# A change to a kernel

A Trainium2 kernel in raw Bass. Each change is traced through the code before it is run; then its result is given, and at the end why.

## The inputs

The reference program's inputs, by name, type and shape:

~~~text
L0_attn_X: float32 [1, 4096, 256]
L0_attn_Wq: float32 [256, 256]
L0_attn_bq: float32 [256]
L0_attn_Wk: float32 [256, 256]
L0_attn_bk: float32 [256]
L0_attn_Wv: float32 [256, 256]
L0_attn_bv: float32 [256]
L0_ffn_wqkv: float32 [2, 256, 1536]
L0_ffn_q_scale: float32 [2, 64]
L0_ffn_k_scale: float32 [2, 64]
L0_ffn_wo: float32 [2, 512, 256]
L0_ffn_ln_g: float32 [2, 256]
L0_ffn_ln_b: float32 [2, 256]
L0_ffn_w1: float32 [2, 256, 1364]
L0_ffn_b1: float32 [2, 1364]
L0_ffn_w2: float32 [2, 682, 256]
L0_ffn_b2: float32 [2, 256]
L0_c: float32 [1, 256]
L0_wmod: float32 [256, 1536]
L1_attn_W_Q: float32 [256, 256]
L1_attn_W_K: float32 [256, 256]
L1_attn_W_V: float32 [256, 256]
L1_attn_W_O: float32 [256, 256]
L1_ffn_gate_w: float32 [256, 8]
L1_ffn_w1: float32 [8, 256, 1024]
L1_ffn_w2: float32 [8, 1024, 256]
L1_c: float32 [1, 256]
L1_wmod: float32 [256, 1536]
~~~

## The kernel

This version passes the check below. Parts that the changes do not touch are left out, as marked.

~~~python
import math
from contextlib import ExitStack, contextmanager
import numpy as np
import concourse.bass as bass
from concourse import mybir
F32 = mybir.dt.float32
F16 = mybir.dt.float16
BF16 = mybir.dt.bfloat16
I32 = mybir.dt.int32
U32 = mybir.dt.uint32
ACT = mybir.ActivationFunctionType
ALU = mybir.AluOpType
AX = mybir.AxisListType
P = 128
N = 4096
D = 256
KD = D // P
TILES = N // P
CHUNK = 512
TPC = CHUNK // P
# ... lines 21 to 23 left out
DEPTH, HEADS, DH, WINDOW = 2, 8, 64, 128
INNER = HEADS * DH
# ... lines 26 to 34 left out
def need(eng, sem, n):
    eng.wait_ge(sem, n + CREDIT)
def credit(eng, *sems):
    for sem in sems:
        eng.sem_inc(sem, CREDIT)
# ... lines 40 to 42 left out
def stage(nc, name, *names):
    with ExitStack() as ctx:
        sems = [ctx.enter_context(nc.semaphore(f"{name}_{n}")) for n in names]
        with nc.Block() as block:
            yield block, dict(zip(names, sems))
        numbers = [sem.num for sem in sems]
        nc.all_engine_barrier(sems_to_clear=range(min(numbers), max(numbers) + 1))
# ... lines 50 to 53 left out
def ahead_in_pairs(eng, count, first, second, slots=2):
# ... lines 55 to 72 left out
STATISTICS = "six", "moments", "var", "rstd"
def statistics_buffers(nc, ctx, name):
    b = Memory()
    b.half_gap = ctx.enter_context(nc.sbuf_tensor(f"{name}_half_gap", [P, TILES], F32))
    b.var = ctx.enter_context(nc.sbuf_tensor(f"{name}_var", [P, TILES], F32))
# ... lines 78 to 103 left out
def modulation_buffers(nc, ctx, name):
    def sb(part, shape):
        return ctx.enter_context(nc.sbuf_tensor(f"{name}_{part}", shape, F32))
# ... lines 107 to 215 left out
def attention0_projections(nc, m, a):
    with ExitStack() as ctx:
        def sb(name, shape, dt=F32):
            return ctx.enter_context(nc.sbuf_tensor(f"a0_{name}", shape, dt))
# ... lines 220 to 223 left out
        normed = sb("normed", [P, 2, TPC, D])
        ht = sb("ht", [P, 2, KD, CHUNK])
        v = sb("v_whole", [P, 2, 2, D])
        with stage(nc, "a0", "w_in", "normed", "turned", "ht", "mm", "high", "ev", "v", "v_high", "v_low") as (block, s):
# ... lines 228 to 236 left out
            def _(dve):
                credit(dve, s["normed"], s["ev"], s["v"])
                def norm(c, u):
                    need(dve, s["turned"], KD * (c - 1))
                    for j in range(TPC):
                        t = c * TPC + j
                        n = dve.tensor_scalar(normed[:, u, j:j + 1, :], m.x[:, bass.ts(t, 1), :], m.mean[:, bass.ts(t, 1)],
                                              m.rstd[:, bass.ts(t, 1)], ALU.subtract, ALU.mult)
                    n.then_inc(s["normed"], 1)
# ... lines 246 to 261 left out
                def high(c, u):
                    act.wait_ge(s["w_in"], 16 * LOADS)
                    for n in range(2 * KD):
                        need(act, s["mm"], 6 * c + n + 1)
                        to, b = (m.qt, bcol["q"]) if n < KD else (m.kt, bcol["k"])
                        act.activation(to[:, n % KD, 0, bass.ts(c, CHUNK)], m.ps[:, 2 + n, :], ACT.Identity,
                                       bias=b[:, n % KD:n % KD + 1]).then_inc(s["high"], 1)
                    for b in range(2):
                        need(act, s["v"], 2 * c + b + 1)
                        act.copy(m.v[:, bass.ts(c * 2 + b, 2), 0:D], v[:, b, :, :]).then_inc(s["v_high"], 1)
# ... lines 272 to 323 left out
        self.layer, self.to, self.at, self.width, self.loads = layer, to, at, width, loads
PIECE = 3 * D
def weight_pieces(m):
    pieces = []
    for layer in range(DEPTH):
# ... lines 329 to 354 left out
        tiles, rows = MLP_TILES // 2, MLP_TILES // 2 * P
# ... lines 356 to 360 left out
def attention0(nc, m, f):
    Q = 2 * P
    KEY_PAIRS = N // Q
    STEPS = N // Q * KEY_PAIRS
    LESS, SOFT, LOW, WEIGH, DONE, STATS = 19, 20, 21, 23, 24, 28
    RING, PARTS, SCORE_BANKS = 24, 4, 3
# ... lines 367 to 371 left out
    with ExitStack() as ctx:
        def sb(name, shape, dt=F32):
            return ctx.enter_context(nc.sbuf_tensor(f"s0_{name}", shape, dt))
        ring = sb("ring", [P, RING, 2, Q])
        parts = sb("parts", [P, PARTS, 2, 2, Q], F16)
# ... lines 377 to 383 left out
        add = sb("add", [P, 2, D])
        whole = sb("whole", [P, PIECE])
        split = sb("split", [P, 2, PIECE], F16)
        pieces = weight_pieces(m)
        with stage(nc, "s0", "w_whole", "w_scaled", "w_high", "w_low", "w_free", "w_out", "ones", "scored", "copied", "max", "merged", "turned", "top", "lowered", "diagonal", "spread", "shift", "less", "exp", "high", "low", "pv",
# ... lines 389 to 410 left out
            def _(sp):
                for n, piece in enumerate(pieces):
                    after(sp, s["w_free"], n)
                    load_piece(sp, f, n, piece.layer, whole, s["w_whole"])
                    if n:
                        before = pieces[n - 1]
# ... lines 417 to 423 left out
            def _(pe):
# ... lines 425 to 445 left out
                def weigh(n):
# ... lines 447 to 450 left out
                    for u in range(2):
                        out = m.ps[:, OUT + 2 * (b % 2) + u, :]
                        for t in range(2):
                            high, low = (parts[:, n % PARTS, part, t, u * P:(u + 1) * P] for part in range(2))
                            first, end = k == 0 and t == 0, k == KEY_PAIRS - 1 and t == 1
# ... lines 456 to 470 left out
            def _(act):
                def copy(n):
                    act.wait_ge(s["scored"], n + 1)
                    after(act, s["low"], n - RING + 1)
                    act.copy(ring[:, n % RING, :, :].rearrange("p t q -> p (t q)"), m.ps[:, n % SCORE_BANKS, :]).then_inc(s["copied"], 1)
# ... lines 476 to 560 left out
QUARTER = P // 4
# ... lines 562 to 567 left out
def transformer_input(nc, m, f, next_c, next_wmod):
    NEG = -1e30
    FIRST, SLOTS = TPC, 3
    GATES_AFTER = 6
    with ExitStack() as ctx:
        normed = ctx.enter_context(nc.sbuf_tensor("y0_normed", [P, SLOTS, TPC, D], F32))
        minus = ctx.enter_context(nc.sbuf_tensor("y0_minus", [P, TILES], F32))
# ... lines 575 to 577 left out
        rows = ctx.enter_context(nc.sbuf_tensor("y0_rows", [P, 4, D], F32))
        with stage(nc, "y0", "table_in", "attention_in", "zeroed", "selected", "spread", "minus", "normed", "scaled", "y", "rows_out", *MODULATION, *STATISTICS) as (block, s):
            parts = slice(0, FIRST), slice(FIRST, TILES)
# ... lines 581 to 613 left out
                    dve.scalar_tensor_tensor(minus[:, part], m.mean[:, part], -1.0, m.rstd[:, part], ALU.mult, ALU.mult).then_inc(s["minus"], 1)
# ... lines 615 to 647 left out
ROW_STATISTICS = "moments", "half", "shifted", "sums", "var", "rstd", "back"
EARLY_TILES = 24
ROW_PARTS = (0, EARLY_TILES), (EARLY_TILES, TILES)
def half_rows_on_vector(dve, m, s, n):
    part = slice(*ROW_PARTS[n])
    gap, mean2, sq = m.gap[:, :, part], m.mean2[:, :, part], m.sq[:, :, part]
    even, odd = m.y_six[:, :, part, 1], m.y_six[:, :, part, 4]
    dve.tensor_tensor(gap, even, odd, ALU.subtract).then_inc(s["moments"], 1)
    dve.tensor_tensor(mean2, even, odd, ALU.add).then_inc(s["moments"], 1)
    dve.tensor_tensor(sq, m.y_six[:, :, part, 2], m.y_six[:, :, part, 5], ALU.add).then_inc(s["moments"], 1)
    dve.wait_ge(s["moments"], 3)
    dve.tensor_scalar(mean2, mean2, 0.5, None, ALU.mult).then_inc(s["moments"], 1)
    dve.scalar_tensor_tensor(gap, gap, P / 4.0, gap, ALU.mult, ALU.mult).then_inc(s["moments"], 1)
    dve.wait_ge(s["moments"], 5)
    dve.tensor_tensor(sq, sq, gap, ALU.add).then_inc(s["half"], 1)
def move_down(sp, m, s, n):
    first, last = ROW_PARTS[n]
# ... lines 665 to 669 left out
def rows_on_vector(dve, m, s, n):
    part = slice(*ROW_PARTS[n])
    first, second, gap = m.mean2[:, 0, part], m.moved[:, 0, part], m.gap[:, 0, part]
# ... lines 673 to 688 left out
def move_up(sp, m, s, n):
    first, last = ROW_PARTS[n]
# ... lines 691 to 708 left out
def local_attention(nc, m, b, f, layer):
# ... lines 710 to 714 left out
    RING, SLOTS, EDGE = 6, 3, 16
# ... lines 716 to 722 left out
    with ExitStack() as ctx:
        def sb(name, shape, dt=F32):
            return ctx.enter_context(nc.sbuf_tensor(f"la{layer}_{name}", shape, dt))
# ... lines 726 to 736 left out
        parts = sb("parts", [P, 2, 2, 2, INNER], F16)
# ... lines 738 to 748 left out
        def exists(w):
            return 0 <= w < TILES
# ... lines 751 to 760 left out
        with stage(nc, f"la{layer}", "mlp_in", "six", *ROW_STATISTICS, "consts", "y_high", "y_low", "y_even", "y_odd", "edge", "qk_mm", "v_mm", "table_even", "table_odd", "cs", "squares", "summed", "ss", "rnorm",
                   "rot", "added", "qk", "high", "low", "q_even", "q_odd", "k_even", "k_odd", "q_next", "k_before", "found", "top", "shift", "shift_t", "rows_even", "rows_odd",
                   "score", "exp", "v", "pv", "recip", "o", "ot_high", "ot_low", "proj", "y") as (block, s):
            y_in, q_in, k_in, rows_in, table_in = ((s[f"{n}_even"], s[f"{n}_odd"]) for n in ("y", "q", "k", "rows", "table"))
# ... lines 765 to 823 left out
            def _(pool):
# ... lines 825 to 831 left out
                pool.tensor_copy(gain_rot[:, :, 1, :], gain[:, :, 0, :]).then_inc(s["consts"], 1)
                pool.wait_ge(s["consts"], 1)
                def normalise(w):
                    pool.wait_ge(s["rnorm"], w + 1)
                    pool.wait_ge(s["added"], w + 1)
                    whole = straight[:, w % 2, :].rearrange("p (h d) -> p h d", d=DH)
# ... lines 838 to 850 left out
                def edge(w):
# ... lines 852 to 854 left out
                    pool.tensor_copy(yt[:, :, 1, EDGE - 1:EDGE], yt[:, :, 1, last:last + 1]).then_inc(s["edge"], 1)
# ... lines 856 to 882 left out
            def _(pe):
                pe.wait_ge(s["consts"], 1)
                def find(w, r):
# ... lines 886 to 890 left out
                    first = 0 if w else 1
# ... lines 892 to 898 left out
                def score(w, r):
# ... lines 900 to 906 left out
                    for b in range(blocks):
                        for h in range(2):
                            out = m.ps[:, SCORE + h, :].rearrange("p (g b q) -> p g b q", g=2, b=2)[:, :, b, :]
                            first = head(r, h, 0)
# ... lines 911 to 937 left out
                def weigh(w, r):
# ... lines 939 to 942 left out
                    for part in range(3):
                        for i, (key, b) in enumerate(blocks):
                            for h in range(2):
                                for g in range(2):
                                    to = (2 * h + g) * QUARTER
                                    col = (2 * (2 * r + g) + h) * DH + part * QUARTER
                                    by = ones[:, :] if part == 2 else v[:, key % SLOTS, col:col + QUARTER]
# ... lines 950 to 981 left out
            def _(act):
# ... lines 983 to 1005 left out
                def high(w):
                    act.wait_ge(s["qk"], w + 1)
                    landed(act, q_in, w - 2)
                    landed(act, k_in, w - 2)
                    act.copy(parts[:, w % 2, :, 0, :], straight[:, w % 2, :].rearrange("p (n e) -> p n e", n=2)).then_inc(s["high"], 1)
# ... lines 1011 to 1018 left out
                def high_y(w):
                    landed(act, y_in, w - 2)
                    act.copy(y_parts[:, w % 2, 0, :], m.y[:, w, :]).then_inc(s["y_high"], 1)
# ... lines 1022 to 1042 left out
            def _(dve):
                dve.wait_ge(s["consts"], 1)
                def find(w, r):
                    dve.wait_ge(s["found"], ROUNDS * w + r + 1)
                    after(dve, s["top"], ROUNDS * w + r)
                    first = 0 if w else P
                    for g in range(2):
                        for h in range(2):
                            n = head(r, h, g)
                            t = dve.tensor_tensor_reduce(masked[:, h, g, first:2 * P], m.ps[:, FOUND + h, g * 2 * P + first:(g + 1) * 2 * P], near[:, first:2 * P],
# ... lines 1053 to 1058 left out
                def low(w):
                    dve.wait_ge(s["high"], w + 1)
                    dve.tensor_tensor(parts[:, w % 2, :, 1, :], straight[:, w % 2, :].rearrange("p (n e) -> p n e", n=2), parts[:, w % 2, :, 0, :],
                                      ALU.subtract).then_inc(s["low"], 1)
                def rotate(w):
# ... lines 1064 to 1070 left out
                    cos, sin = (cs[:, w % 2, n, :].rearrange("p (b d) -> p b d", b=2).unsqueeze(2) for n in range(2))
                    dve.tensor_tensor(to, qk, cos.broadcast_to([P, 2, HEADS, DH]), ALU.mult)
                    for half in range(2):
                        here, there = slice(half * HALF, (half + 1) * HALF), slice((1 - half) * HALF, (2 - half) * HALF)
                        t = dve.tensor_tensor(to_crossed[:, :, :, here], qk[:, :, :, there],
                                              sin[:, :, :, here].broadcast_to([P, 2, HEADS, HALF]), ALU.mult)
# ... lines 1077 to 1082 left out
                def divide(w, r):
# ... lines 1084 to 1087 left out
                    dve.tensor_tensor(o[:, r, :].rearrange("p (d q) -> p d q", d=2), m.ps[:, OUT, 0:2 * P].rearrange("p (d q) -> p d q", d=2),
                                      rtotal[:, :].unsqueeze(1).broadcast_to([P, 2, P]), ALU.mult).then_inc(s["o"], 1)
# ... lines 1090 to 1098 left out
                def step(i):
# ... lines 1100 to 1118 left out
                    if i == HALF_ROWS:
                        dve.wait_ge(s["six"], EARLY_TILES)
                        half_rows_on_vector(dve, m, s, 0)
# ... lines 1122 to 1124 left out
                dve.wait_ge(s["mlp_in"], 16 * MLP_LOADS)
                dve.tensor_scalar(b.b1_scaled[:, :], b.b1[:, 0, :], WEIGHT_SCALE, None, ALU.mult)
def gated_mlp(nc, m, b, a, layer, masks):
    SCALE = MLP_SCALE
    TERMS = (0, 0), (0, 1), (1, 0)
    ET = MLP_TILES
# ... lines 1131 to 1137 stand in the diff
    low_rest = slice(REST_AT, REST_AT + REST)
    def gate_rows(e):
        return low_rest if e == ET - 1 else slice(0, P)
    last = layer == DEPTH - 1
    with ExitStack() as ctx:
        def sb(name, shape, dt=F32):
            return ctx.enter_context(nc.sbuf_tensor(f"gm{layer}_{name}", shape, dt))
        normed = sb("normed", [P, 2, TPC, D])
        parts = sb("parts", [P, 2, TPC, 2, D], F16)
        ht = sb("ht", [P, 2, 2, KD, EDGE + CHUNK], F16)
        before = sb("before", [P, 1])
        lng_row, lnb_row = sb("lng_row", [P, D]), sb("lnb_row", [P, D])
        gelu = sb("gelu", [P, 2, CHUNK])
        hid_whole = sb("hid_whole", [P, 2, CHUNK])
        hid = sb("hid", [P, 2, 2, ET, CHUNK], F16)
        w2_flat = sb("w2", [P, 2, MLP_W2], F16)
# ... lines 1154 to 1160 stand in the diff
                    step(k * 2, 0)
                    step(k * 2 + 1, 1)
                step(CHUNKS - 2, 0)
                step(CHUNKS - 1, 1)
            def exists(c):
                return not isinstance(c, int) or c < CHUNKS
            x_sems = {n: s[f"x_{n}"] for n in STATISTICS}
            @block.sync
            def _(sp):
                for to, name in ((lng_row, "ln_g"), (lnb_row, "ln_b")):
                    sp.dma_start(to[:, :], layer_of(a[name], layer).rearrange("o d -> (o d)").partition_broadcast(P)).then_inc(s["rows_in"], 16)
                w2_split = layer_of(m.w2_split, layer).rearrange("o p s e -> (o p) s e")
                full = (ET - 1) * D
                sp.dma_start(w2_flat[:, :, 0:full], w2_split[:, :, 0:full]).then_inc(s["w2_in"], 16)
                sp.dma_start(w2_flat[:, 1, full:], w2_split[:, 1, full:]).then_inc(s["w2_in"], 16)
                for to in (0, REST_AT):
# ... lines 1177 to 1188 stand in the diff
                move_down(sp, m, s, 1)
                if not last:
                    load_attention(sp, m, a, layer + 1, s["next_in"])
                move_up(sp, m, s, 1)
                for c in range(1, CHUNKS):
                    turn(c)
                if not last:
                    sp.wait_ge(s["next_in"], 16 * ATTENTION_LOADS)
                sp.wait_ge(s["back"], 32)
            @block.gpsimd
            def _(pool):
# ... lines 1200 to 1206 stand in the diff
                    need(pool, s["ht"], 16 * TPC * (c + 1))
# ... lines 1208 to 1218 stand in the diff
                        edge(c, u)
                    if exists(c + 2):
                        gain(c + 2, u)
                pool.wait_ge(s["rows_in"], 32)
                gain(1, 1)
                rows_on_gpsimd(pool, m, s, 1)
                for c in range(CHUNKS):
                    step(c, c % 2)
                if last:
                    attention1_constants(pool, masks, s["consts"])
# ... lines 1229 to 1251 stand in the diff
                        to = hid[low_rest, u, 0, e, :] if e == ET - 1 else hid[:, u, 1, e, :]
                        dve.scalar_tensor_tensor(to, hid_whole[rows, e % 2, :], 1 / SCALE, hid[rows, u, 0, e, :],
                                                 ALU.mult, ALU.subtract).then_inc(s["hid"], 1)
                    need(dve, s["out"], TPC * (c - 1))
                    for e in range(ET):
                        need(dve, s["a_mm"], ET * c + e + 1)
                        need(dve, s["gelu"], ET * c + e + 1)
                        need(dve, s["hid"], ET * c + e - 2 + 1)
                        rows = slice(0, sizes[e])
                        dve.scalar_tensor_tensor(hid_whole[rows, e % 2, :], m.ps[rows, 2 * (e % RING), :], b.b1_scaled[rows, e:e + 1],
                                                 gelu[rows, e % 2, :], ALU.add, ALU.mult).then_inc(s["hid_whole"], 1)
                        if e:
# ... lines 1264 to 1274 stand in the diff
                    dve.tensor_tensor(y, y, m.modb[:, 5:6, :].broadcast_to([P, TPC, D]), ALU.mult).then_inc(s["weighted"], 1)
                def add(c):
                    dve.wait_ge(s["weighted"], c + 1)
                    x, y = m.x[:, c * TPC:(c + 1) * TPC, :], m.y[:, c * TPC:(c + 1) * TPC, :]
                    dve.tensor_tensor(x, x, y, ALU.add).then_inc(s["x"], 1)
                def moments(c):
# ... lines 1281 to 1293 left out
                def last_chunk(c):
                    need(dve, s["b2"], c + 1)
                    for j in range(TPC):
# ... lines 1297 to 1301 left out
                        dve.tensor_tensor(y, y, m.modb[:, 5, :], ALU.mult).then_inc(s["weighted"], 1)
                        dve.wait_ge(s["weighted"], c + j + 1)
# ... lines 1304 to 1310 left out
                        need(dve, s["out"], TPC * c + j + 1)
                        y = m.y[:, bass.ts(c * TPC + j, 1), :]
                        dve.scalar_tensor_tensor(y, m.ps[:, 6 + j % 2:7 + j % 2, 0:D], 1 / SCALE, y, ALU.mult, ALU.add).then_inc(s["y"], 1)
                        if between:
                            between(j)
                def step(c, u):
# ... lines 1317 to 1334 stand in the diff
                    run(step, dve.Fori)
                else:
                    for c in range(CHUNKS):
                        if c + 1 < CHUNKS:
                            gate(c, c % 2)
                            residual(c, add_to_x(c - 1) if c else None)
                        else:
                            gate(c, c % 2, add_to_x(c - 1))
                            last_chunk(c)
                        if c == EARLY_CHUNKS:
                            statistics_of_part(dve, m, after, x_sems, 0)
# ... lines 1346 to 1362 stand in the diff
                        need(act, s["hid_whole"], ET * c + e + 1)
                        rows = slice(0, sizes[e])
                        act.activation(hid[rows, u, 0, e, :], hid_whole[rows, e % 2, :], ACT.Copy, scale=1 / SCALE).then_inc(s["hid_high"], 1)
                    for e in range(ET):
                        need(act, s["g_mm"], ET * c + e + 1)
                        need(act, s["hid_whole"], ET * c + e - 2 + 1)
                        rows = slice(0, sizes[e])
                        act.activation(gelu[rows, e % 2, :], m.ps[gate_rows(e), 2 * (e % RING) + 1, :], ACT.Gelu, bias=b.b1[gate_rows(e), 1, e:e + 1],
                                       scale=1 / SCALE).then_inc(s["gelu"], 1)
                        if e:
                            hid_high(e - 1)
# ... lines 1374 to 1380 stand in the diff
            def _(pe):
                credit(pe, s["a_mm"], s["g_mm"], s["out"])
                def up_rest(c, u, e):
                    need(pe, s["gelu"], ET * c + e - RING + 1)
                    need(pe, s["hid_whole"], ET * c + e - RING + 1)
                    terms = [(k, p, q) for k in range(KD) for p, q in TERMS]
                    for i, (k, p, q) in enumerate(terms):
                        for part, made in ((1, s["g_mm"]), (0, s["a_mm"])):
# ... lines 1389 to 1393 left out
                def up(c, u, tiles):
                    need(pe, s["ht"], 16 * TPC * (c + 1))
                    if isinstance(c, int) and c == 0:
                        pe.wait_ge(s["edge_low"], 1)
                    else:
                        need(pe, s["edge"], c)
                    for e in tiles:
# ... lines 1401 to 1403 left out
                        for part, mm_sem, free in ((1, s["g_mm"], s["gelu"]), (0, s["a_mm"], s["hid_whole"])):
# ... lines 1405 to 1411 left out
                def down(c, u):
                    need(pe, s["hid"], ET * (c + 1))
                    pe.wait_ge(s["w2_in"], 16 * W2_LOADS)
                    for j in range(TPC):
                        need(pe, s["y"], TPC * c + j - 2 + 1)
                        terms = [(e, p, q) for e in range(ET - 1) for p, q in TERMS] + [(ET - 1, 0, 0), (ET - 1, 0, 1)]
                        for i, (e, p, q) in enumerate(terms):
                            mm = pe.matmul(m.ps[:, 6 + j % 2, 0:D], hid[:, u, p, e, j * P:(j + 1) * P], w2[:, q, e, :],
# ... lines 1420 to 1426 left out
                pe.wait_ge(s["minus"], 1)
                pe.matmul(m.ps[:, 7, 0:1], m.pick[0:1, :], minus[0:1, :], start=True, stop=True).then_inc(s["first"], 1)
                up(0, 0, range(AHEAD))
                run(step, pe.Fori)
GROUP = 4
# ... lines 1432 to 1436 left out
V_ROW = L1_HEADS * (L1_DH + 1)
# ... lines 1438 to 1455 left out
def attention1_projections(nc, m, a, b):
    OUTS = 2 * KD
    HP = P // 2
    STORES = 2
    with ExitStack() as ctx:
        def sb(name, shape, dt=F32):
            return ctx.enter_context(nc.sbuf_tensor(f"a1_{name}", shape, dt))
        w = sb("w", [P, 3, KD, D])
        normed = sb("normed", [P, 2, TPC, D])
        ht = sb("ht", [P, 2, KD, CHUNK])
# ... lines 1466 to 1468 left out
        parts = sb("parts", [P, OUTS, 2, CHUNK], F16)
        minus = sb("minus", [P, TILES])
        ones16 = b.q[0:SHIFT_ROWS, 0, 0, :]
        with stage(nc, "a1", "w_in", "modb_in", "table_even", "table_odd", "ones", "ones16", "q_in", "minus", "normed", "turned", "ht", "mm", "v_mm", "rot", "sum", "high", "low", "v", "out_0", "out_1", "out_2", "out_3", "ones_in", "keys_in") as (block, s):
            table_in, parts_out = (s["table_even"], s["table_odd"]), [s[f"out_{n}"] for n in range(OUTS)]
            @block.sync
            def _(sp):
# ... lines 1476 to 1479 left out
                for half in range(2):
                    row = half * ROWS + KEY_PARTS * L1_DH
                    sp.dma_start(m.keys[row:row + SHIFT_ROWS, :, :].rearrange("p n t -> p (n t)").rearrange("p (c t) -> p c t", t=CHUNK),
                                 ones16.unsqueeze(1).broadcast_to([SHIFT_ROWS, PAIRS * CHUNKS, CHUNK])).then_inc(s["ones_in"], 16)
                def store(c, u):
                    for n in range(OUTS):
                        for part, made in enumerate((s["high"], s["low"])):
                            need(sp, made, OUTS * c + n + 1)
                            rows = m.qk[n // KD, part, :, :].rearrange("(d i h) t -> i d h t", d=L1_DH, i=KD)[n % KD]
                            sp.dma_start(rows[:, :, bass.ts(c, CHUNK)], parts[:, n, part, :]).then_inc(parts_out[n], 16)
# ... lines 1490 to 1522 left out
                dve.scalar_tensor_tensor(minus[:, :], m.mean[:, :], -1.0, m.rstd[:, :], ALU.mult, ALU.mult).then_inc(s["minus"], 1)
# ... lines 1524 to 1527 left out
                        dve.tensor_tensor(parts[:, n, 1, :], straight[:, n, :], parts[:, n, 0, :], ALU.subtract).then_inc(s["low"], 1)
# ... lines 1529 to 1544 left out
            def _(act):
                credit(act, s["normed"], s["ht"], s["high"], s["v"], *parts_out)
                act.wait_ge(s["minus"], 1)
                def norm(c, u):
                    need(act, s["turned"], KD * (c - 1))
                    for j in range(TPC):
                        t = bass.ts(c * TPC + j, 1)
                        n = act.activation(normed[:, u, j:j + 1, :], m.x[:, t, :], ACT.Identity, bias=minus[:, t], scale=m.rstd[:, t])
                    n.then_inc(s["normed"], 1)
# ... lines 1554 to 1560 left out
                def high(c, u, norm_ahead=None):
                    for n in range(OUTS):
                        if norm_ahead and n == KD:
                            norm_ahead()
                        need(act, s["sum"], OUTS * c + n + 1)
                        need(act, parts_out[n], 16 * STORES * c)
                        act.copy(parts[:, n, 0, :], straight[:, n, :]).then_inc(s["high"], 1)
                    for b in range(2):
                        need(act, s["v_mm"], 2 * c + b + 1)
                        act.copy(m.v17[:, bass.ts(c * 2 + b, 2), :, 0:L1_DH],
                                 m.ps[:, 6 + b, :].rearrange("p (j h d) -> p j h d", j=2, d=L1_DH)).then_inc(s["v"], 1)
# ... lines 1572 to 1612 left out
def attention1_buffers(nc, ctx):
    def sb(name, shape, dt=F32):
        return ctx.enter_context(nc.sbuf_tensor(f"s1_{name}", shape, dt))
# ... lines 1616 to 1623 left out
    low, high = slice(0, ROWS), slice(ROWS, P)
# ... lines 1625 to 1631 left out
    for part, own in ((0, low), (1, high)):
# ... lines 1633 to 1643 left out
    for part, own in ((0, low), (1, high)):
# ... lines 1645 to 1686 left out
def attention1(nc, m, b):
    OUT, TURN = 6, 7
    SLOTS = 3
# ... lines 1690 to 1700 left out
    with ExitStack() as ctx:
        def sb(name, shape, dt=F32):
            return ctx.enter_context(nc.sbuf_tensor(f"s1_{name}", shape, dt))
# ... lines 1704 to 1711 left out
        with stage(nc, "at", *(f"keys_{c}" for c in late), "q_even", "q_odd", "found", "max", "top", "shift_high", "shift", "top_t", "shift_t", "rows_in", "score", "exp", "pv", "o_t", "o_turned",
# ... lines 1713 to 1719 left out
            def turn_bank_free(eng, kind, u):
                before = turn_before.get((kind, u))
# ... lines 1722 to 1749 left out
            def _(pe):
# ... lines 1751 to 1792 left out
                def weigh(a, half):
# ... lines 1794 to 1800 left out
                    if begin < end:
                        for h in range(GROUP):
                            first = kt * V_ROW + (g * GROUP + h) * (L1_DH + 1)
# ... lines 1804 to 1909 left out
def output_and_scores(nc, m, a):
    SLOTS = 3
    EARLY = 6
    O_BANK, OUT_BANK, H_BANK, SCORES_BANK, PROBS_BANK = 0, 2, 4, 6, 7
    PARTS = range(0, EARLY), range(EARLY, CHUNKS)
# ... lines 1915 to 1922 left out
    with ExitStack() as ctx:
        def sb(name, shape, dt=F32):
            return ctx.enter_context(nc.sbuf_tensor(f"os_{name}", shape, dt))
# ... lines 1926 to 1929 left out
        minus = sb("minus", [P, TILES])
# ... lines 1931 to 1935 left out
        ht = room(2, KD, CHUNK)
        parts = sb("parts", [P, SLOTS, TPC, 2, D], F16)
        scores = room(2, CHUNK)
        with stage(nc, "os", "wo_in", "gate_in", "o_turned", "ot", "out", "gated", "x", "six", "moments", "var", "rstd", "minus", "normed", "scaled", "h",
                   "h_high", "h_low", "h_out_0", "h_out_1", "h_out_2", "h_turned", "ht", "scores_t", "scores", "turned", "top", "less", "exp", "total", "recip", "probs") as (block, s):
            h_out = [s[f"h_out_{u}"] for u in range(SLOTS)]
            tiles = [slice(c * TPC, (c + 1) * TPC) for c in range(CHUNKS)]
            in_bank = [m.ps[:, bank, 0:TE].rearrange("p (t e) -> p t e", e=EXPERTS) for bank in (PROBS_BANK, O_BANK)]
            def exists(c):
                return 0 <= c < CHUNKS
            @block.sync
            def _(sp):
                sp.dma_start(wo[:, :, :], a["WO"].rearrange("(k p) e -> p k e", p=P)).then_inc(s["wo_in"], 16)
                sp.dma_start(gate_w[:, :, :], a["L1_ffn_gate_w"].rearrange("(k p) e -> p k e", p=P)).then_inc(s["gate_in"], 16)
                for c in range(CHUNKS):
                    sp.wait_ge(s["h_low"], c + 1)
                    sp.dma_start(m.h[c * CHUNK:(c + 1) * CHUNK, 0:D].rearrange("(t p) d -> p t d", p=P),
                                 parts[:, c % SLOTS, :, :, :].rearrange("p t a d -> p t (a d)").bitcast(F32)).then_inc(h_out[c % SLOTS], 16)
# ... lines 1954 to 2011 left out
            def _(act):
                def take_o(c):
                    if c >= 2:
                        act.wait_ge(s["out"], 2 * (c - 1))
                    for k in range(KD):
                        act.wait_ge(s["o_turned"], KD * c + k + 1)
                        act.copy(ot[:, c % 2, k, :], m.ps[:, O_BANK + k, :]).then_inc(s["ot"], 1)
                def normalise(c):
                    act.wait_ge(s["minus"], c + 1)
# ... lines 2021 to 2023 left out
                    for j in range(TPC):
                        t = c * TPC + j
                        n = act.activation(h[:, c % SLOTS, j, :], m.x[:, t, :], ACT.Identity, bias=minus[:, t:t + 1], scale=m.rstd[:, t:t + 1])
                    n.then_inc(s["normed"], 1)
                def take_h(c):
                    if c >= 2:
                        act.wait_ge(s["scores_t"], c - 1)
                    for k in range(KD):
                        act.wait_ge(s["h_turned"], KD * c + k + 1)
                        act.copy(ht[:, c % 2, k, :], m.ps[:, H_BANK + k, :]).then_inc(s["ht"], 1)
                def high(c):
                    act.wait_ge(s["h"], c + 1)
                    if c >= SLOTS:
                        act.wait_ge(h_out[c % SLOTS], 16 * (c // SLOTS))
                    act.copy(parts[:, c % SLOTS, :, 0, :], h[:, c % SLOTS, :, :]).then_inc(s["h_high"], 1)
                def take_scores(c):
# ... lines 2040 to 2042 left out
                    act.copy(scores[0:EXPERTS, c % 2, :], m.ps[0:EXPERTS, SCORES_BANK, :]).then_inc(s["scores"], 1)
                take_o(0)
                take_o(1)
                for i in range(CHUNKS + 3):
                    if exists(i - 1):
                        normalise(i - 1)
                    if exists(i - 3):
                        take_scores(i - 3)
# ... lines 2051 to 2058 stand in the diff
                    act.activation(probs, probs, ACT.Exp).then_inc(s["exp"], 1)
            @block.vector
            def _(dve):
                def gate(c):
                    if c >= 2:
                        dve.wait_ge(s["x"], c - 1)
                    for half in range(2):
                        dve.wait_ge(s["out"], 2 * c + half + 1)
                        dve.tensor_tensor(gated[:, c % 2, 2 * half:2 * half + 2, :], m.ps[:, OUT_BANK + half, :].rearrange("p (t d) -> p t d", d=D),
                                          m.modb[:, 2:3, :].broadcast_to([P, 2, D]), ALU.mult).then_inc(s["gated"], 1)
# ... lines 2069 to 2071 left out
                def statistics(c):
# ... lines 2073 to 2079 left out
                    dve.tensor_tensor(half_gap[:, part], even, odd, ALU.subtract)
# ... lines 2081 to 2088 left out
                def modulate(c):
                    now = h[:, c % SLOTS, :, :]
                    dve.wait_ge(s["normed"], c + 1)
                    dve.tensor_tensor(now, now, m.modb[:, 4:5, :].broadcast_to([P, TPC, D]), ALU.mult).then_inc(s["scaled"], 1)
                    dve.wait_ge(s["scaled"], c + 1)
                    dve.tensor_tensor(now, now, m.modb[:, 3:4, :].broadcast_to([P, TPC, D]), ALU.add).then_inc(s["h"], 1)
                def softmax(n):
                    part = PARTS[n]
                    now = slice(part.start * TPC, part.stop * TPC)
# ... lines 2098 to 2102 left out
                    dve.tensor_tensor(probs, in_bank[n][:, now, :], top[:, now].unsqueeze(2).broadcast_to(shape), ALU.subtract).then_inc(s["less"], 1)
# ... lines 2104 to 2108 left out
                    dve.tensor_tensor(probs, probs, total[:, now].unsqueeze(2).broadcast_to(shape), ALU.mult).then_inc(s["probs"], 1)
# ... lines 2110 to 2119 left out
            def _(pool):
                def low(c):
                    pool.wait_ge(s["h_high"], c + 1)
                    pool.tensor_tensor(parts[:, c % SLOTS, :, 1, :], h[:, c % SLOTS, :, :], parts[:, c % SLOTS, :, 0, :], ALU.subtract).then_inc(s["h_low"], 1)
                def rows(c):
# ... lines 2125 to 2128 left out
                    pool.tensor_tensor(minus[:, tiles[c]], m.mean[:, tiles[c]], m.rstd[:, tiles[c]], ALU.mult).then_inc(s["minus"], 1)
# ... lines 2130 to 2134 left out
FT = EHID // P
EXPERT_SCALE = 64.0
def expert_buffers(nc, ctx):
    def sb(name, shape, dt=F32):
        return ctx.enter_context(nc.sbuf_tensor(f"ex_{name}", shape, dt))
    b = Memory()
    b.whole = sb("whole", [P, 2, KD * EHID])
# ... lines 2142 to 2144 left out
    b.parts = [lambda u, i: b.w1[:, u, i, :, :].rearrange("p k f -> p (k f)"), lambda u, i: b.w2[:, u, i, :, :].rearrange("p f d -> p (f d)")]
    return b
def load_expert(eng, b, a, e, loaded):
    eng.dma_start(b.whole[:, 0, :].rearrange("p (k f) -> p k f", k=KD), a["L1_ffn_w1"][bass.ts(e, 1)].rearrange("o (k p) f -> p (o k) f", p=P)).then_inc(loaded, 16)
    eng.dma_start(b.whole[:, 1, :].rearrange("p (f d) -> p f d", f=FT), a["L1_ffn_w2"][bass.ts(e, 1)].rearrange("o (f p) d -> p (o f) d", p=P)).then_inc(loaded, 16)
def choose_tokens(nc, m, b, a):
# ... lines 2151 to 2160 left out
    with ExitStack() as ctx:
        def sb(name, shape, dt=F32):
            return ctx.enter_context(nc.sbuf_tensor(f"ct_{name}", shape, dt))
# ... lines 2164 to 2342 left out
def experts(nc, m, b, a):
# ... lines 2344 to 2347 left out
    with ExitStack() as ctx:
        def sb(name, shape, dt=F32):
            return ctx.enter_context(nc.sbuf_tensor(f"ex_{name}", shape, dt))
# ... lines 2351 to 2354 left out
        ht = sb("ht", [P, 2, 2, KD, CHUNK], F16)
        hid_whole = sb("hid_whole", [P, 2, CHUNK])
        hid = sb("hid", [P, 2, 2, FT, CHUNK], F16)
        y = sb("y", [P, 2, SLOT_TILES, D])
        with stage(nc, "ex", "w_in", "w_high", "w_low", "which", "h_even_0", "h_even_1", "h_odd_0", "h_odd_1", "ht", "up", "gelu",
                   "hid_high", "hid", "gate", "down", "y", "added", "summed", "issue") as (block, s):
            h_in = (s["h_even_0"], s["h_even_1"]), (s["h_odd_0"], s["h_odd_1"])
            def exists(e):
                return not isinstance(e, int) or e < EXPERTS
            def first(e):
# ... lines 2365 to 2386 left out
            def _(act):
# ... lines 2388 to 2397 left out
                def gelu(e, x):
# ... lines 2399 to 2484 left out
                        dve.tensor_tensor(hid[:, x, 1, f, :], hid_whole[:, f % 2, :], hid[:, x, 0, f, :], ALU.subtract).then_inc(s["hid"], 1)
# ... lines 2486 to 2569 left out
    rows = [np.repeat(half, heads, axis=0) for half in (cos, cos, sin, -sin)]
# ... lines 2571 to 2582 left out
def program(nc, a, out):
    m = Memory()
    with ExitStack() as ctx:
        def sb(name, shape, dt=F32):
            return ctx.enter_context(nc.sbuf_tensor(name, shape, dt))
# ... lines 2588 to 2605 left out
        with ExitStack() as scope:
            m.qt = scope.enter_context(nc.sbuf_tensor("a0_qt", [P, KD, 2, N], F16))
            m.kt = scope.enter_context(nc.sbuf_tensor("a0_kt", [P, KD, 2, N], F16))
# ... lines 2609 to 2611 left out
        with ExitStack() as scope:
            b = Memory()
            def sc(name, shape):
                return scope.enter_context(nc.sbuf_tensor(name, shape, F32))
# ... lines 2616 to 2664 left out
~~~

## The check

Each version is built for the chip and then run in the instruction-level simulator with its race detector on. The run must end, and the outputs must be finite and agree with the reference within bounds. A version can fail by a data race, a semaphore race, a deadlock, NaN or inf, wrong values, a read of memory that it has not written, or a refusal by the build. The simulator fills memory that was never written with NaN and refuses most reads of bytes that still belong to an earlier tile.

## Change 1, to the kernel above

~~~diff
--- before.py
+++ after.py
@@ -1131,7 +1131,7 @@
     RING, AHEAD = 3, 2
     EDGE = 16
     HIGH_AT, LOW_AT = 0, 1
-    NORMED_BY = {2: 0, 3: 1, 4: 2, 5: 3}
+    NORMED_BY = {0: 0, 1: 1, 2: 2, 3: 3}
     REST = HID - (ET - 1) * P
     W2_LOADS = 4
     sizes = [min(P, HID - e * P) for e in range(ET)]
@@ -1154,7 +1154,7 @@
         w2 = w2_flat[:, :, :].rearrange("p s (k d) -> p s k d", k=ET)
         minus = sb("minus", [P, 1])
         after = statistics_buffers(nc, ctx, "gm") if last else None
-        with stage(nc, f"gm{layer}", "weighted", "x", "consts", *(f"x_{n}" for n in STATISTICS), "next_in", "w2_in", "minus", "first", *ROW_STATISTICS, "zeroed", "before", "edge_high", "edge_low", "edge", "normed", "rows_in", "first_gained", "first_whole", "gained", "whole", "high", "low", "ht", "a_mm", "g_mm", "gelu",
+        with stage(nc, f"gm{layer}", "weighted", "x", "consts", *(f"x_{n}" for n in STATISTICS), "next_in", "w2_in", "minus", "first", *ROW_STATISTICS, "zeroed", "before", "edge_high", "edge_low", "edge", "normed", "rows_in", "first_gained", "first_whole", "first_high", "first_low", "gained", "whole", "high", "low", "ht", "a_mm", "g_mm", "gelu",
                    "hid_whole", "hid_high", "hid", "out", "b2", "y") as (block, s):
             def run(step, loop):
                 with loop(0, CHUNKS // 2 - 1) as k:
@@ -1177,12 +1177,14 @@
                     sp.dma_start(w2_flat[to:to + REST_AT, 0, full:], w2_split[0:REST_AT, 0, full:]).then_inc(s["w2_in"], 16)
                 credit(sp, s["ht"])
                 def turn(c):
-                    sp.wait_ge(s["low"], c + 1)
                     if c:
+                        need(sp, s["low"], c)
                         need(sp, s["ht"], 16 * TPC * c)
                         need(sp, s["a_mm"], ET * (c - 1))
                     for j in range(TPC):
                         at = EDGE + j * P
+                        if c == 0:
+                            sp.wait_ge(s["first_low"], j + 1)
                         sp.dma_start_transpose(ht[:, c % 2, :, :, at:at + P].rearrange("p a k t -> p (a k) t"),
                                                parts[:, c % 2, j, :, :].rearrange("p a d -> p (a d)")).then_inc(s["ht"], 16)
                 turn(0)
@@ -1200,7 +1202,7 @@
                 credit(pool, s["b2"], s["edge"])
                 pool.memset(hid[:, :, :, ET - 1, :], 0.0).then_inc(s["zeroed"], 1)
                 def bias(c, u):
-                    need(pool, s["normed"], c + 1)
+                    need(pool, s["normed"], TPC * (c + 1))
                     y = m.y[:, bass.ts(c, TPC), :]
                     pool.tensor_tensor(y, y, b.b2[:, :].unsqueeze(1).broadcast_to([P, TPC, D]), ALU.add).then_inc(s["b2"], 1)
                 def edge(c, u):
@@ -1208,11 +1210,12 @@
                     need(pool, s["a_mm"], ET * c)
                     pool.tensor_copy(ht[:, 1 - u, :, 1, EDGE - 1:EDGE], ht[:, u, :, 1, EDGE + CHUNK - 1:EDGE + CHUNK]).then_inc(s["edge"], 1)
                 def gain(c, u):
-                    need(pool, s["normed"], c + 1)
-                    whole = normed[:, u, :, :]
-                    pool.tensor_tensor(whole, whole, lng_row[:, :].unsqueeze(1).broadcast_to([P, TPC, D]), ALU.mult).then_inc(s["gained"], 1)
-                    pool.wait_ge(s["gained"], c)
-                    pool.tensor_tensor(whole, whole, lnb_row[:, :].unsqueeze(1).broadcast_to([P, TPC, D]), ALU.add).then_inc(s["whole"], 1)
+                    for j in range(TPC):
+                        whole = normed[:, u, j, :]
+                        need(pool, s["normed"], TPC * c + j + 1)
+                        pool.tensor_tensor(whole, whole, lng_row[:, :], ALU.mult).then_inc(s["gained"], 1)
+                        pool.wait_ge(s["gained"], TPC * (c - 1) + j + 1)
+                        pool.tensor_tensor(whole, whole, lnb_row[:, :], ALU.add).then_inc(s["whole"], 1)
                 def step(c, u):
                     bias(c, u)
                     if exists(c + 1):
@@ -1229,23 +1232,31 @@
                     powers_of_parts(pool, m, x_sems)
             @block.vector
             def _(dve):
-                credit(dve, s["normed"], s["hid_whole"], s["hid"], s["y"])
+                credit(dve, s["normed"], s["low"], s["hid_whole"], s["hid"], s["y"])
                 def norm(c, u, rows=range(TPC)):
-                    if not isinstance(c, int) or c >= 2:
-                        dve.wait_ge(s["low"], c - 1)
+                    need(dve, s["low"], c - 2)
                     for j in rows:
                         t = bass.ts(c * TPC + j, 1)
                         for h, (mean, rstd) in enumerate(((m.own[:, 0, :], m.own[:, 1, :]), (m.next[:, 0, :], m.next[:, 1, :]))):
                             n = dve.tensor_scalar(normed[:, u, j:j + 1, h * P:(h + 1) * P], m.y[:, t, h * P:(h + 1) * P],
                                                   mean[:, t], rstd[:, t], ALU.subtract, ALU.mult)
-                    if TPC - 1 in rows:
                         n.then_inc(s["normed"], 1)
                 def parts_low(c, u):
-                    dve.wait_ge(s["high"], c + 1)
+                    need(dve, s["high"], c)
                     dve.scalar_tensor_tensor(parts[:, u, :, 1, :], normed[:, u, :, :], 1.0, parts[:, u, :, 0, :], ALU.mult, ALU.subtract).then_inc(s["low"], 1)
+                def whole_of_first(j):
+                    parts_of_row = [(slice(0, P), m.own), (slice(P, D), m.next)]
+                    for h, by in parts_of_row:
+                        n = dve.scalar_tensor_tensor(normed[:, 0, j, h], m.y[:, j, h], by[:, 0, j:j + 1], lng_row[:, h], ALU.subtract, ALU.mult)
+                    n.then_inc(s["first_gained"], 1)
+                    dve.wait_ge(s["first_gained"], j + 1)
+                    for h, by in parts_of_row:
+                        n = dve.scalar_tensor_tensor(normed[:, 0, j, h], normed[:, 0, j, h], by[:, 1, j:j + 1], lnb_row[:, h], ALU.mult, ALU.add)
+                    n.then_inc(s["first_whole"], 1)
+                def low_of_first(j):
+                    dve.wait_ge(s["first_high"], j + 1)
+                    dve.scalar_tensor_tensor(parts[:, 0, j, 1, :], normed[:, 0, j, :], 1.0, parts[:, 0, j, 0, :], ALU.mult, ALU.subtract).then_inc(s["first_low"], 1)
                 def gate(c, u, between=None):
-                    if exists(c + 2):
-                        dve.wait_ge(s["back"], 32)
                     def low(e):
                         need(dve, s["hid_high"], ET * c + e + 1)
                         rows = slice(0, sizes[e])
@@ -1264,11 +1275,13 @@
                             low(e - 1)
                         if e == LOW_AT and exists(c + 1):
                             parts_low(c + 1, 1 - u)
-                        elif e and e <= TPC + 1 and exists(c + 2):
+                        if e in NORMED_BY and exists(c + 2):
                             norm(c + 2, u, range(NORMED_BY[e], NORMED_BY[e] + 1))
                         if between:
                             between(e)
                     low(ET - 1)
+                    if exists(c + 2):
+                        dve.wait_ge(s["back"], 32)
                 def weight(c):
                     need(dve, s["y"], TPC * (c + 1))
                     y = m.y[:, c * TPC:(c + 1) * TPC, :]
@@ -1317,18 +1330,16 @@
                     gate(c, u)
                     residual(c)
                 dve.scalar_tensor_tensor(minus[:, :], m.own[:, 0, 0:1], -1.0, m.own[:, 1, 0:1], ALU.mult, ALU.mult).then_inc(s["minus"], 1)
-                norm(0, 0)
-                need(dve, s["normed"], 1)
                 dve.wait_ge(s["rows_in"], 32)
-                whole = normed[:, 0, :, :]
-                dve.tensor_tensor(whole, whole, lng_row[:, :].unsqueeze(1).broadcast_to([P, TPC, D]), ALU.mult).then_inc(s["first_gained"], 1)
-                dve.wait_ge(s["first_gained"], 1)
-                dve.tensor_tensor(whole, whole, lnb_row[:, :].unsqueeze(1).broadcast_to([P, TPC, D]), ALU.add).then_inc(s["first_whole"], 1)
-                norm(1, 1)
-                parts_low(0, 0)
+                for j in range(TPC):
+                    whole_of_first(j)
+                    if j:
+                        low_of_first(j - 1)
+                low_of_first(TPC - 1)
+                half_rows_on_vector(dve, m, s, 1)
                 dve.wait_ge(s["edge_high"], 1)
                 dve.tensor_tensor(ht[:, 0, 1, 1, EDGE - 1:EDGE], before[:, :], ht[:, 0, 0, 1, EDGE - 1:EDGE], ALU.subtract).then_inc(s["edge_low"], 1)
-                half_rows_on_vector(dve, m, s, 1)
+                norm(1, 1)
                 rows_on_vector(dve, m, s, 1)
                 dve.wait_ge(s["zeroed"], 1)
                 if not last:
@@ -1346,17 +1357,17 @@
                     statistics_of_part(dve, m, after, x_sems, 1)
             @block.scalar
             def _(act):
-                credit(act, s["gelu"], s["hid_high"])
+                credit(act, s["high"], s["gelu"], s["hid_high"])
                 act.wait_ge(s["first"], 1)
                 act.activation(before[:, :], m.ps[:, 7, 0:1], ACT.Identity, bias=b.lnb[:, 1:2], scale=b.lng[:, 1:2]).then_inc(s["before"], 1)
                 act.wait_ge(s["before"], 1)
                 act.copy(ht[:, 0, 0, 1, EDGE - 1:EDGE], before[:, :]).then_inc(s["edge_high"], 1)
+                def high_of_first(j):
+                    act.wait_ge(s["first_whole"], j + 1)
+                    act.copy(parts[:, 0, j, 0, :], normed[:, 0, j, :]).then_inc(s["first_high"], 1)
                 def high(c, u):
-                    if isinstance(c, int) and c == 0:
-                        act.wait_ge(s["first_whole"], 1)
-                    else:
-                        act.wait_ge(s["whole"], c)
-                        need(act, s["ht"], 16 * TPC * (c - 1))
+                    act.wait_ge(s["whole"], TPC * c)
+                    need(act, s["ht"], 16 * TPC * (c - 1))
                     act.copy(parts[:, u, :, 0, :], normed[:, u, :, :]).then_inc(s["high"], 1)
                 def gelus(c, u):
                     def hid_high(e):
@@ -1374,7 +1385,8 @@
                         if e == HIGH_AT and exists(c + 1):
                             high(c + 1, 1 - u)
                     hid_high(ET - 1)
-                high(0, 0)
+                for j in range(TPC):
+                    high_of_first(j)
                 act.wait_ge(s["zeroed"], 1)
                 run(gelus, act.Fori)
             @block.tensor
@@ -2051,8 +2063,8 @@
                     if exists(i + 2):
                         take_o(i + 2)
                     if exists(i - 2):
+                        take_h(i - 2)
                         high(i - 2)
-                        take_h(i - 2)
                 for n, part in enumerate(PARTS):
                     probs = m.probs[:, part.start * TPC:part.stop * TPC, :]
                     act.wait_ge(s["less"], n + 1)
~~~

### Trace

1. The hunks in order.
 - `NORMED_BY` becomes `{0: 0, 1: 1, 2: 2, 3: 3}`.
 - The stage gains semaphores `first_high` and `first_low`.
 - `turn` on the sync queue: `need(sp, s["low"], c)` for c > 0, and `first_low` at j + 1 per row tile for c == 0.
 - `bias` on gpsimd: the threshold on `normed` goes from c + 1 to `TPC * (c + 1)`.
 - `gain`: done per row tile j, waiting on `normed` at `TPC * c + j + 1` and on `gained` at `TPC * (c - 1) + j + 1`.
 - Vector: `low` gets a credit; `norm` increments `normed` per row; `parts_low` waits `high` at c; `whole_of_first` and `low_of_first` are new; the `back` wait moves to the end of `gate`.
 - The vector prologue loses `norm(0, 0)`, the whole-chunk gain and `parts_low(0, 0)`; it gets the row loop, and `half_rows_on_vector` moves up.
 - Scalar: `high` gets a credit; `high_of_first` replaces `high(0, 0)`; `high(c)` waits `whole` at `TPC * c`.
 - Output stage: `take_h(i - 2)` now precedes `high(i - 2)`.

2. New operands in `whole_of_first`. `normed[:, 0, j, h]`, `m.y[:, j, h]` and `lng_row[:, h]` are all [128, 128], and `by[:, 0, j:j + 1]` is a [128, 1] scalar. The argument order matches the older `m.ps[...], b.b1_scaled[rows, e:e + 1], gelu[...], ALU.add, ALU.mult`. The values are (y - mean) * g, then * rstd + b. That equals the old (y - mean) * rstd * g + b apart from rounding. The row constants are guarded by `dve.wait_ge(s["rows_in"], 32)`. The in-place second pass reads what the first wrote, and `dve.wait_ge(s["first_gained"], j + 1)` sits between, as the Trainium skill's VectorE page asks for a same-engine read after write. The arithmetic holds.

3. Chunk 0 handover. Does each reader wait for row j? `high_of_first(j)` waits `first_whole` at j + 1; `low_of_first(j)` waits `first_high` at j + 1; `turn(0)` waits `first_low` at j + 1 before transpose j. For j = 0 and 3 the values are 1 and 4, and each chain yields four increments. No cycle: the vector engine issues `whole_of_first(1)`, then `low_of_first(0)`, and scalar needs only `first_whole` 1 for that. Scalar's earlier wait on `first` comes from PE's matmul, which waits `minus`, issued before the loop. Closed.

4. Counts of `low` and `high` from chunk 1. `high(1)` makes `high` 1, and `parts_low(1)` needs 1. `low` becomes 1, and `turn(1)` needs 1. `norm(2)` needs `low` at 0, so is slot 0 of `normed` free? `gate(0)` first needs `a_mm` at 1. PE's `up(0)` needs `ht` at 16 * 4, and those transposes wait `first_low` 1 to 4. So chunk 0's reads are finished before `norm(2)` overwrites the slot. For c = 7, `norm` needs `low` at 5, which chunk 5 produces. Consistent.

5. Counts of `normed`. Who increments it? Only `norm`, once per j now: `n.then_inc(s["normed"], 1)`. With `norm(0, 0)` removed and `whole_of_first` incrementing `first_gained` and `first_whole` instead, the first increments come from `norm(1, 1)`. Apart from the credit, which `need` adds back exactly, `normed` runs 1, 2, 3, 4 for chunk 1, then 5 to 8 for chunk 2, and ends at 7 * 4 = 28 after chunk 7.

6. Does `gain` agree with those counts? In `gain(1, 1)`, `need(pool, s["normed"], TPC * c + j + 1)` asks for 5, 6, 7, 8 with c = 1. Chunk 1 supplies only 1 to 4. The neighbouring line, `pool.wait_ge(s["gained"], TPC * (c - 1) + j + 1)`, counts from chunk 1, asking for 1 to 4. The two disagree by one chunk. In the old code `norm(0, 0)` gave 1 and `norm(1, 1)` gave 2, matching `c + 1`; the per-row form keeps that base although chunk 0's increments are gone.

7. Can chunk 2 supply the missing counts in time? `norm(2)` is issued from `gate(0)`. At e = 0, if the vector engine gets there, `e in NORMED_BY` issues row 0, and `normed` reaches 5. Then `gain(1, 1)` completes row j = 0, and `whole` is 1. At e = 1 = `LOW_AT` the vector engine first issues `parts_low(1, 1)`, which waits `high` at 1. `high(1)` on scalar waits `whole` at TPC * 1 = 4. Pool needs `normed` at 6 for its second row. That sixth increment is `norm(2)` row 1, which follows `parts_low(1)` on the vector queue. Vector waits on scalar, scalar on pool, pool on vector. The cycle is closed.

8. Could another increment break it? The `normed` credit is one matching CREDIT on the vector engine, and the printed prologue contains only `norm(1, 1)`. Pool reaches `gain(1, 1)` before `rows_on_gpsimd` and before any `step`, so nothing on pool bypasses it. If `rows_on_vector(dve, m, s, 1)` waits on pool's results, the stop is earlier still; those lines are left out, but either way it is a stop.

9. `bias` shows the same base. `bias(0)` needs 4, which chunk 1 supplies. The last, `bias(7)`, needs 32 while the total is 28. A second hang stands there independently.

10. The moved `back` wait. `gate(0)` now normalises chunk 2, tiles 8 to 11, before it. Part 1 of the row statistics covers tiles 24 to 31 and, through `m.next`, the last row of tile 23, so chunk 5 onward, normalised from `gate(3)` on, after the wait at the end of `gate(0)`. Closed for the tiles involved.

11. The output stage swap. `take_h` waits `h_turned` and writes `ht`; `high` waits `h` and its slot's store. The PE lines producing `h_turned` are left out, so a dependence on `parts` cannot be checked there. This stage comes after the gated MLP anyway.

12. Weighing. No race appears before pool's wait in the new first-chunk chains, and the operand forms are legal in what is printed. The off-by-one-chunk threshold on `normed` is certain on every schedule and is met in the first trip of the gated MLP of the first layer. The forecast is a hang, with vector, scalar and gpsimd waiting in a ring.

Verdict before the run: it deadlocks (chance of passing: 3 in 100).

### Result

The version deadlocked.

~~~text
DeadlockException: Deadlock detected!
simulate(): machine quiescent with 37 timeline(s) still parked — deadlock:
  core 0 I-20577: parked on SemWait { wait: SyncWait { sync_type: semaphore, id: 251, ant_name: Some("gm0_rstd"), wait_mode: sem_ge_imm, wait_value: Some(1), wait_reg: None }, receive_overhead_ns: 0 }
  core 0 I-20641: parked on SemWait { wait: SyncWait { sync_type: semaphore, id: 122, ant_name: Some("gm0_normed"), wait_mode: sem_ge_imm, wait_value: Some(70), wait_reg: None }, receive_overhead_ns: 35 }
  core 0 I-20919: parked on SemWait { wait: SyncWait { sync_type: semaphore, id: 109, ant_name: Some("gm0_gelu"), wait_mode: sem_ge_reg, wait_value: None, wait_reg: Some("DVE_tmp_20914") }, receive_overhead_ns: 11 }
[cut]
~~~

## Trying a fix

Steps 6, 7 and 9 found this. The `gm0_normed` wait for 70 fits `gain(1, 1)` at j = 1, 64 plus 6 if `CREDIT` is 64. The `gm0_gelu` wait is vector's, held before `parts_low(1, 1)` because scalar sits in `high(1)`; `gm0_rstd` is likely downstream.

~~~diff
--- before.py
+++ after.py
@@ -1203,5 +1203,5 @@
                 pool.memset(hid[:, :, :, ET - 1, :], 0.0).then_inc(s["zeroed"], 1)
                 def bias(c, u):
-                    need(pool, s["normed"], TPC * (c + 1))
+                    need(pool, s["normed"], TPC * c)
                     y = m.y[:, bass.ts(c, TPC), :]
                     pool.tensor_tensor(y, y, b.b2[:, :].unsqueeze(1).broadcast_to([P, TPC, D]), ALU.add).then_inc(s["b2"], 1)
@@ -1213,5 +1213,5 @@
                     for j in range(TPC):
                         whole = normed[:, u, j, :]
-                        need(pool, s["normed"], TPC * c + j + 1)
+                        need(pool, s["normed"], TPC * (c - 1) + j + 1)
                         pool.tensor_tensor(whole, whole, lng_row[:, :], ALU.mult).then_inc(s["gained"], 1)
                         pool.wait_ge(s["gained"], TPC * (c - 1) + j + 1)
~~~

`gain(1, 1)` now asks for 1 to 4, and `bias(7)` for 28, the total. `bias(0)` asks for 0, but gpsimd has by then waited for all four rows of `norm(1, 1)`, which vector issues after its `first_gained` waits, so chunk 0's reads of `m.y` are over. What remains is a fault hidden behind the hang, chiefly in the output stage swap, whose PE lines are left out. Chance of passing: 84 in 100.

The patched version passed the check.

The run confirms the two thresholds and shows no fault behind the hang; the patched version was not run on a chip. The patch cures the fault and keeps the row-wise change. It gives up a guard of its own for `bias(0)`, whose threshold is now 0: the order rests on `gain(1, 1)` standing before it on gpsimd. The output stage swap passed with the rest but was not tested alone.

## Why change 1 failed

A wait for at least a count must be met by increments that do not themselves depend on that wait being passed. An increment that exists but stands behind the wait, such as the sixth one here, helps no more than one that never comes, such as those past 28. Before the change, `norm(0, 0)` gave `normed` its first increment and each chunk one more, so `c + 1` was right in both `gain` and `bias`. A chip would hang too (not run): the skill's debugging page names unsatisfiable semaphore waits as a cause.

The trace in hindsight. The forecast was right. Step 6 decided it. Step 7 has the right three engines and pool's correct stop at 6, but a false link: "At e = 1 = `LOW_AT` the vector engine first issues `parts_low(1, 1)`". Before it stands `need(dve, s["gelu"], ET * c + e + 1)`, where vector parks. Step 8's doubt about `rows_on_vector`, resting on left-out lines, is settled: vector got past it into the gate. Step 9's second shortfall, in `bias(7)`, is real, and the patched version mends it with `TPC * c`. Step 11's swap also rested on left-out lines; the patched version keeps it and passes.

To carry over. When a change removes, adds or splits increments of a semaphore, recount every wait on that semaphore from the first remaining increment, at the first and the last trip, and check that each increment counted can come before the wait is passed.
